# A change to a kernel

A Trainium2 kernel in raw Bass. Each change is traced through the code before it is run; then its result is given, and at the end why.

## The inputs

From the reference program:

~~~python
kernel_name = 'mk_conv_seq_d2_conv_nchw512_6b88d6'
~~~

The reference program's inputs, by name, type and shape:

~~~text
x: float32 [8, 512, 32, 32]
L0_conv_gn_weight: float32 [512]
L0_conv_gn_bias: float32 [512]
L0_conv_qkv_w: float32 [1536, 512]
L0_conv_qkv_b: float32 [1536]
L0_conv_out_w: float32 [512, 512]
L0_conv_out_b: float32 [512]
L1_conv_w_qkv: float32 [1536, 512, 1, 1]
L1_conv_w_dw: float32 [1536, 1, 5, 5]
L1_conv_w_pw: float32 [1536, 8, 1, 1]
L1_conv_w_proj: float32 [512, 1024, 1, 1]
~~~

## The kernel

This version passes the check below. Parts that the changes do not touch are left out, as marked.

~~~python
from contextlib import ExitStack
import numpy as np
import concourse.bass as bass
from concourse import mybir
P = 128
F32 = mybir.dt.float32
F32R = mybir.dt.float32r
ALU = mybir.AluOpType
ACT = mybir.ActivationFunctionType
AX_X = mybir.AxisListType.X
NB, C, H, W = 8, 512, 32, 32
L = H * W
CB = C // P
NHEAD, CH = 8, 64
PAIRS = NHEAD // 2
QB = L // P
GN_EPS = 1e-5
TAPS = 5
PAD = TAPS // 2
HP = H + 2 * PAD
DIM = 8
HEADS_SET = P // DIM
SETS = C // P
BLOCKS = 3 * SETS
ATT_EPS = 1e-15
HALF = 512
UNITS = NHEAD * QB
NW = P + HEADS_SET
FILL_FIRST, FILL_LAST = 21, 9
QK_AT = (6, 8, 10, 12)
RING = 4
TAP_STEPS = TAPS * TAPS
CONV_STEPS = TAP_STEPS + 1
CHAIN = [1 if i < 3 else (0 if i % 2 else 1) for i in range(TAP_STEPS)]
CHUNK = [6, 5, 5, 5, 5]
def layer1_chunks():
    chunks = []
    for m in range(BLOCKS + 1):
        j, t = divmod(m, 3)
        window = [[] for _ in CHUNK]
        if t != 2 and m < BLOCKS:
            window[1].append(("P1", m + 1, 0))
            window[3].append(("P1", m + 1, 1))
        if t == 1:
            window[0] += [("PW", m - 1, 0), ("PW", m - 1, 1), ("TK", j, 0)]
            window[1] += [("TK", j, 1)]
            if m > 1:
                window[2] += [("TB", 1, j - 1, h) for h in range(2)]
            window[4] += [("TV", j, 0), ("TV", j, 1)]
        if t == 2:
            window[0] += [("VK", 0, j)]
            window[1] += [("NUM", 0, j, 0), ("NUM", 0, j, 1)]
            window[2] += [("NUM", 0, j, 2), ("PW", m - 1, 0)]
            window[3] += [("PW", m - 1, 1)]
            if m + 1 < BLOCKS:
                window[2].insert(1, ("P1", m + 1, 0))
                window[3].insert(0, ("P1", m + 1, 1))
            window[4] += [("TB", 0, j, h) for h in range(2)]
        if t == 0 and m > 0:
            last = m == BLOCKS
            window[0] += [("PW", m - 1, 0), ("PW", m - 1, 1)]
            window[2] += [("VK", 1, j - 1)]
            window[3] += [("NUM", 1, j - 1, 0)]
            window[4] += [("NUM", 1, j - 1, 1), ("NUM", 1, j - 1, 2)]
            if last:
                window[4] += [("TB", 1, j - 1, h) for h in range(2)]
        for r, groups in enumerate(window):
            lo = sum(CHUNK[:r])
            steps = [("CONV", m, i) for i in range(lo, lo + CHUNK[r])] if m < BLOCKS else []
            if groups or steps:
                chunks.append((groups, steps))
    return chunks
GROUPS = ("P1", "MEAN", "VAR", "V", "QK", "PW", "TK", "TV", "VK", "NUM", "TB", "AV", "SPREAD", "PROJ", "OUT")
BY_VECTOR = ("VK", "NUM", "PROJ", "OUT")
def timeline(l0, l1, l2):
    chunks = layer1_chunks() if l1 else []
    done, out = [0], []
    def add(groups, steps):
        steps, late = list(steps), []
        per = -(-len(steps) // max(1, len(groups)))
        for g in groups:
            out.append(g)
            part, steps = steps[:per], steps[per:]
            out.extend(part[:1])
            out.extend(late)
            late = [("COPY", g)] if g[0] in BY_VECTOR else []
            out.extend(part[1:])
        out.extend(steps[:1] + late + steps[1:])
    def take(upto):
        groups, steps = [], []
        while done[0] < min(upto, len(chunks)):
            groups += chunks[done[0]][0]
            steps += chunks[done[0]][1]
            done[0] += 1
        return groups, steps
    if l1:
        out += [("P1", 0, 0), ("P1", 0, 1)]
    if l0:
        out.append(("STATS",))
    first = [("PROJ", i) for i in range(2 * CB)] if l2 else []
    if l0:
        first.insert(min(1, len(first)), ("MEAN",))
        first.insert(min(3, len(first)), ("VAR",))
        first += [("V", i) for i in range(QB)] + [("QK", 0, t, h) for t in (1, 0) for h in range(2)]
    fill = FILL_FIRST if l0 else 13
    for i, step in enumerate(first):
        g, s = take((i + 1) * fill // len(first))
        add([step] + g, s)
    if l0:
        out += [("SPLIT", 0), ("S", 0), ("MAX", 0), ("EXP", 0)]
        rest = len(chunks) - done[0] - FILL_LAST
        begun = done[0]
        span = 2 * QB
        for n in range(UNITS):
            g, s = take(begun + (n + 1) * rest // UNITS if l1 else 0)
            nxt = n + 1 < UNITS
            j, at = divmod(n, span)
            if j + 1 < PAIRS and at in QK_AT:
                r = QK_AT.index(at)
                g = [("QK", j + 1, 1 - r // 2, r % 2)] + g
            c = n // 4
            scaling = [[("RECIP", c - 1)], [("WIDE", c - 1)], [("SPREAD", c - 1)], [("NORM", c - 1)]][n % 4] if c else []
            k = len(s) // 2
            if nxt and at == span - 1:
                out += [("T", n), ("SPLIT", j + 1), ("AV", c), ("COPY", ("AV", c))]
                add(g, s[:k])
                out += [("S", n + 1), ("MAX", n + 1)] + scaling + [("EXP", n + 1)] + s[k:]
                continue
            if nxt:
                out.append(("S", n + 1))
            add(g[:len(g) // 2], s[:k])
            if nxt:
                out.append(("MAX", n + 1))
            add(g[len(g) // 2:], s[k:-1])
            out += scaling
            if n % 4 == 0 and at > 0:
                out.append(("AV", c - 1))
            if nxt:
                out.append(("EXP", n + 1))
            if n % 4 == 0 and at > 0:
                out.append(("COPY", ("AV", c - 1)))
            out += s[-1:]
            out.append(("T", n))
        c = UNITS // 4 - 1
        out += [("AV", c), ("COPY", ("AV", c)), ("RECIP", c), ("WIDE", c)]
        for i in range(2 * CB):
            if i == CB - 2:
                out += [("SPREAD", c), ("NORM", c)]
            g, s = take(done[0] + 1 if i % 2 else 0)
            add([("OUT", i)] + g, s)
    while done[0] < len(chunks):
        g, s = take(done[0] + 1)
        add(g, s)
    return out
def build(nc, x, w0qk, w0v, w0out, w1, wproj, pw, dw, gnw, gnb, qk_bias, v_bias, out_bias,
          identity, block_mask, head_mask, ones, out):
    FLAGS = [(True, False, False), (True, True, False), (True, True, True), (False, True, True), (False, False, True)]
    BEGIN, SECOND, STEADY, DRAIN, END = FLAGS
    STEPS = {f: timeline(*f) for f in FLAGS}
    INDEX = {}
    for f, steps in STEPS.items():
        INDEX[f] = {s: i for i, s in enumerate([s for s in steps if s[0] in GROUPS])}
    G0, G2 = len(INDEX[BEGIN]), len(INDEX[END])
    G1 = len(INDEX[SECOND]) - G0
    assert len(INDEX[STEADY]) == G0 + G1 + G2 and G0 % 2 == 0 and G1 % 2 == 0 and G2 % 2 == 0
    x1_dram = nc.dram_tensor("x1_dram", (NB, C, L), F32, kind="Internal").ap()
    ctx = ExitStack()
    with ctx:
        def sb(name, shape, dt=F32):
            return ctx.enter_context(nc.sbuf_tensor(name, shape, dt))
        def psum(name, shape):
            return ctx.enter_context(nc.psum_tensor(name, shape, F32))
        def sem(name):
            return ctx.enter_context(nc.semaphore(name))
        class Signal:
            def __init__(self, name, l0, l1, l2=0, by=1):
                self.sem, self.l0, self.l1, self.l2, self.by = sem(name), l0, l1, l2, by
            def value(self, it, n):
                if isinstance(it, int):
                    k = self.l0 * min(it, NB) + self.l1 * min(max(it - 1, 0), NB) + self.l2 * max(it - 2, 0)
                    return (k + n) * self.by
                return it * ((self.l0 + self.l1 + self.l2) * self.by) + (n - self.l1 - 2 * self.l2) * self.by
        def positive(v):
            return not (isinstance(v, int) and v <= 0)
        w_small = sb("w_small", [P, CB, C])
        w0qk_sb = sb("w0qk_sb", [P, CB, 2, P])
        w1_sb = sb("w1_sb", [P, CB, 3, P])
        pw_dense = sb("pw_dense", [P, BLOCKS, DIM])
        pw_bd = sb("pw_bd", [P, BLOCKS, P])
        dw_sb = sb("dw_sb", [P, BLOCKS, TAPS * TAPS])
        gnw_sb = sb("gnw_sb", [P, CB])
        gnb_sb = sb("gnb_sb", [P, CB])
        qkb_sb = sb("qkb_sb", [P, PAIRS, 2])
        vb_sb = sb("vb_sb", [P, PAIRS])
        outb_sb = sb("outb_sb", [P, CB])
        outb2 = sb("outb2", [P, CB])
        ident = sb("ident", [P, P])
        bdmask = sb("bdmask", [P, P])
        hmask = sb("hmask", [P, HEADS_SET])
        mean_w = sb("mean_w", [P, P])
        u = sb("u", [P, CB, L])
        qk_raw = sb("qk_raw", [P, 2, L])
        q_st = sb("q_st", [P, 2, L], F32R)
        k_st = sb("k_st", [P, 2, 2, L], F32R)
# ... lines 205 to 231 left out
        wproj_sb = pt[:, :, :, :].rearrange("p a b c -> p (a b c)").rearrange("p (b n) -> p b n", b=2 * SETS)
        part = [probs[i // 2][:, i % 2 * HALF:(i % 2 + 1) * HALF] for i in range(RING)]
        scores = [psum(f"scores{i}", [P, L]) for i in range(2)]
        pt_ps = psum("pt_ps", [P, QB, P])
# ... lines 236 to 251 left out
        emptied = [Signal(f"emptied{i}", G0 // 2, G1 // 2, G2 // 2) for i in range(2)]
        scores_full = Signal("scores_full", UNITS, 0)
        max_done = Signal("max_done", UNITS, 0)
        bias_done = Signal("bias_done", UNITS, 0)
        exp_done = Signal("exp_done", UNITS, 0)
        pt_full = Signal("pt_full", UNITS, 0)
        pt_copied = Signal("pt_copied", UNITS, 0)
        inv_done = Signal("inv_done", UNITS // 4, 0)
        wide_done = Signal("wide_done", UNITS // 4, 0)
        norm_done = Signal("norm_done", UNITS // 4, 0)
        high_done = Signal("high_done", 2 * PAIRS, 0)
        low_done = Signal("low_done", 2 * PAIRS, 0)
# ... lines 264 to 272 left out
        def products(f, it, step):
            return product.value(it, INDEX[f][step] + 1)
        def copies(f, it, *steps):
            last = {}
            for g in sorted(INDEX[f][s] for s in steps):
                last[g % 2] = g
            return [(b, emptied[b].value(it, g // 2 + 1)) for b, g in last.items()]
        block = ctx.enter_context(nc.Block())
        @block.sync
        def _(sp):
# ... lines 283 to 286 left out
            def load_x(it):
                src = x[bass.ds(it, 1)] if not isinstance(it, int) else x[it:it + 1]
                sp.dma_start(u[:], src.rearrange("a (k p) t -> p (a k) t", p=P)).then_inc(x_in.sem, 16)
            def load_x_again(it):
                src = x[bass.ds(it, 1)] if not isinstance(it, int) else x[it:it + 1]
                sp.dma_start(x1[:], src.rearrange("a (k p) t -> p (a k) t", p=P)).then_inc(x_again_in.sem, 16)
            def load_w0qk(j):
                sp.dma_start(w0qk_sb[:], w0qk[j]).then_inc(w0qk_in.sem, 16)
            def load_w1(j):
                sp.dma_start(w1_sb[:], w1[j]).then_inc(w1_in.sem, 16)
# ... lines 297 to 301 left out
            def image(t, i):
                return t[i:i + 1] if isinstance(i, int) else t[bass.ds(i, 1)]
            def iteration(it, f, more):
                l0, l1, l2 = f
                last_image = it - 2 if isinstance(it, int) else sp.snap(it - 2)
                if l2:
# ... lines 308 to 311 left out
                    for i in range(2 * CB):
                        if i >= RING or f == END:
                            sp.wait_ge(out_sent[i % RING].sem, out_sent[i % RING].value(it, i // RING))
                        ob, h = divmod(i, 2)
                        src = image(x1_dram, last_image)[:, ob * P:(ob + 1) * P, h * HALF:(h + 1) * HALF]
                        sp.dma_start(part[i % RING], src.rearrange("a p t -> (a p) t")).then_inc(res_in[i % RING].sem, 16)
                loads = []
                if l0:
                    loads.append((("V", QB - 1), "w0out", 0))
                    loads += [(("QK", j, 0, 1), "w0qk", j + 1) for j in range(PAIRS) if j + 1 < PAIRS or more]
                    if l1:
                        loads.append((("P1", BLOCKS - 1, 1), "x", 0))
                    else:
                        load_x_again(it)
                if l1:
                    loads += [(("P1", 3 * j + 2, 1), "w1", j + 1) for j in range(SETS) if j + 1 < SETS or l0]
                for user, what, j in sorted(loads, key=lambda load: INDEX[f][load[0]]):
                    if what == "x":
                        for which, count in copies(f, it, user):
                            sp.wait_ge(emptied[which].sem, count)
                        load_x_again(it)
                        continue
                    sp.wait_ge(product.sem, products(f, it, user))
                    if what == "w0out":
# ... lines 336 to 338 left out
                    else:
                        load_w0qk(j % PAIRS)
                        if j == PAIRS:
                            load_x(it + 1)
                if l1:
                    if l0:
                        sp.wait_ge(product.sem, products(f, it, ("AV", UNITS // 4 - 1)))
                    elif l2:
                        sp.wait_ge(product.sem, products(f, it, ("PROJ", 2 * CB - 1)))
                    sp.dma_start(wproj_sb[:], wproj).then_inc(wproj_in.sem, 16)
                if l0:
                    if more:
                        for which, count in copies(f, it, ("OUT", 2 * CB - 1)):
                            sp.wait_ge(emptied[which].sem, count)
                        sp.dma_start(w_small[:], w0v).then_inc(w0v_in.sem, 16)
# ... lines 354 to 361 left out
        def _(pe):
# ... lines 363 to 371 left out
            def group(it, f, step):
# ... lines 373 to 376 left out
                kind = step[0]
                if kind in ("MEAN", "VAR"):
                    pe.wait_ge(stats_done.sem, stats_done.value(it, 1 if kind == "MEAN" else 2))
                    rhs = mv[:, 0:1] if kind == "MEAN" else gn[:, 1:2]
                    last = mm(b[:, 0:1], mean_w[:], rhs, start=True, stop=True)
                elif kind == "V":
# ... lines 383 to 386 left out
                    for k in range(CB):
                        last = mm(b[:], u[:, k, tb * P:(tb + 1) * P], w_small[:, k, :],
                                  start=(k == 0), stop=(k == CB - 1))
                elif kind == "QK":
                    _, j, t, h = step
                    if t == 1 and h == 0:
                        pe.wait_ge(w0qk_in.sem, w0qk_in.value(it, j + 1))
                    for k in range(CB):
                        last = mm(b[:], w0qk_sb[:, k, t, :], u[:, k, h * HALF:(h + 1) * HALF],
                                  start=(k == 0), stop=(k == CB - 1))
                elif kind == "AV":
                    c = step[1]
                    j = c // 4
                    pe.wait_ge(pt_copied.sem, pt_copied.value(it, 4 * c + 4))
                    if c == 0:
                        for which, count in copies(f, it, ("V", QB - 2), ("V", QB - 1)):
                            pe.wait_ge(emptied[which].sem, count)
                    for kb in range(QB):
                        for hd in range(2):
                            last = mm(b[hd * CH:(hd + 1) * CH, 0:2 * P],
                                      vy[:, j + 1, kb * P + hd * CH:kb * P + (hd + 1) * CH],
                                      pt[:, hd, kb, :], start=(kb == 0), stop=(kb == QB - 1))
                elif kind == "SPREAD":
                    c = step[1]
                    pe.wait_ge(wide_done.sem, wide_done.value(it, c + 1))
                    for q in range(2):
                        last = nc.tensor.transpose(b[:, q * P:(q + 1) * P],
                                                   inv_wide[:, 2 * q:2 * q + 2, :].rearrange("p a c -> p (a c)"),
                                                   ident[:])
                elif kind == "OUT":
                    h, ob = divmod(step[1], CB)
                    if step[1] == 0:
                        pe.wait_ge(w0out_in.sem, w0out_in.value(it, 1))
                    if ob == 0:
                        pe.wait_ge(norm_done.sem, norm_done.value(it, UNITS // 4 - 2 * (1 - h)))
                    for j in range(PAIRS):
                        last = mm(b[:], w_small[:, j, ob * P:(ob + 1) * P], vy[:, j, h * HALF:(h + 1) * HALF],
                                  start=(j == 0), stop=(j == PAIRS - 1))
                elif kind == "P1":
                    _, m, h = step
                    j, t = divmod(m, 3)
                    if h == 0 and t == 0:
                        pe.wait_ge(w1_in.sem, w1_in.value(it, j + 1))
                    if h == 0 and m == 0:
                        for i in range(2):
                            pe.wait_ge(emptied[i].sem, emptied[i].value(it, 0))
                    for k in range(CB):
                        last = mm(b[:], w1_sb[:, k, t, :], x1[:, k, h * HALF:(h + 1) * HALF],
                                  start=(k == 0), stop=(k == CB - 1))
                elif kind == "PW":
                    _, m, h = step
                    if h == 0:
# ... lines 439 to 442 left out
                    else:
                        for i in range(4):
                            tb = 4 * h + i
                            last = mm(b[:, i * P:(i + 1) * P], a[:, tb * P:(tb + 1) * P], pw_bd[:, m, :],
                                      start=True, stop=True)
                elif kind in ("TK", "TV"):
                    _, j, h = step
                    for which, count in copies(f, it, ("P1", 3 * j + (1 if kind == "TK" else 2), h)):
                        pe.wait_ge(emptied[which].sem, count)
                    for i in range(4):
                        tb = 4 * h + i
                        last = nc.tensor.transpose(b[:, i * P:(i + 1) * P], kv_raw[:, tb * P:(tb + 1) * P], ident[:])
                elif kind == "VK":
                    _, s, j = step
                    if s == 0:
                        for which, count in copies(f, it, *[(kind, j, h) for kind in ("TK", "TV") for h in range(2)]):
                            pe.wait_ge(emptied[which].sem, count)
                    else:
                        for which, count in copies(f, it, *[("PW", 3 * j + t, h) for t in (1, 2) for h in range(2)]):
                            pe.wait_ge(emptied[which].sem, count)
                    for tb in range(QB):
                        last = mm(b[:, 0:P + 1], k_t[:, tb, :], v_t[:, tb, :], start=(tb == 0), stop=(tb == QB - 1))
                elif kind == "NUM":
                    _, s, j, g3 = step
                    if g3 == 0:
                        for which, count in copies(f, it, ("VK", s, j), *[("P1" if s == 0 else "PW", 3 * j, h) for h in range(2)]):
                            pe.wait_ge(emptied[which].sem, count)
                    q = q_orig if s == 0 else q_agg
                    for i, tb in enumerate(range(3 * g3, min(QB, 3 * g3 + 3))):
                        last = mm(b[:, i * NW:(i + 1) * NW], q[:, tb * P:(tb + 1) * P], vk[:], start=True, stop=True)
                elif kind == "TB":
                    _, s, j, h = step
                    for which, count in copies(f, it, *[("NUM", s, j, g3) for g3 in ((0, 1) if h == 0 else (2,))]):
                        pe.wait_ge(emptied[which].sem, count)
                    for i in range(4):
                        last = nc.tensor.transpose(b[:, i * P:(i + 1) * P], num_t[:, 4 * h + i, :], ident[:])
                elif kind == "PROJ":
                    ob, h = divmod(step[1], 2)
                    if step[1] == 0:
                        pe.wait_ge(wproj_in.sem, wproj_in.value(it, 0))
                        if not f[1]:
                            for i in range(2):
                                pe.wait_ge(emptied[i].sem, emptied[i].value(it, 0))
# ... lines 486 to 489 left out
            def iteration(it, f):
                for step in STEPS[f]:
                    if step[0] in GROUPS:
                        group(it, f, step)
                    elif step[0] == "S":
# ... lines 495 to 500 left out
                        for h in range(2):
                            for part in range(2):
                                last = mm(scores[hd][:, h * HALF:(h + 1) * HALF], q_st[:, hd, qb * P:(qb + 1) * P],
                                          k_st[:, hd, part, h * HALF:(h + 1) * HALF],
                                          start=(part == 0), stop=(part == 1))
                        last.then_inc(scores_full.sem, 1)
                    elif step[0] == "T":
# ... lines 508 to 521 left out
        def _(act):
            act.wait_ge(const_in, 16 * 11)
            def fn(dst, src, func, **kw):
                return nc.scalar.activation(dst, src, func, **kw)
            def iteration(it, f):
                for step in STEPS[f]:
                    kind = step[0]
                    g = INDEX[f].get(step)
                    if kind == "EXP":
                        n = step[1]
                        act.wait_ge(max_done.sem, max_done.value(it, n + 1))
                        fn(exp_bias[:, n % 4:n % 4 + 1], neg_max[:, n % 4:n % 4 + 1], ACT.Copy, scale=CH ** -0.5)\
                            .then_inc(bias_done.sem, 1)
                        act.wait_ge(bias_done.sem, bias_done.value(it, n + 1))
                        if n < 2 and f[2]:
                            for sent in out_sent[2 * n:2 * n + 2]:
                                act.wait_ge(sent.sem, sent.value(it, 2 * CB // RING))
# ... lines 539 to 542 left out
                    elif kind == "T":
                        n = step[1]
                        act.wait_ge(pt_full.sem, pt_full.value(it, n + 1))
                        fn(pt[:, n % 2, :, n // 2 % 2 * P:(n // 2 % 2 + 1) * P], pt_ps[:], ACT.Copy)\
                            .then_inc(pt_copied.sem, 1)
                    elif kind == "WIDE":
                        c = step[1]
                        act.wait_ge(inv_done.sem, inv_done.value(it, c + 1))
                        fn(inv_wide[:], inv_sum[:, c % 2, :].unsqueeze(2).broadcast_to((P, 4, CH)), ACT.Copy)\
                            .then_inc(wide_done.sem, 1)
                    elif kind == "COPY" and step[1][0] == "AV":
                        c = step[1][1]
                        g = INDEX[f][step[1]]
                        act.wait_ge(product.sem, products(f, it, step[1]))
                        fn(vy[:, c // 4, c % 4 * 2 * P:(c % 4 + 1) * 2 * P], bank[g % 2][:, 0:2 * P], ACT.Copy)\
                            .then_inc(emptied[g % 2].sem, 1)
                    elif kind == "SPREAD":
                        c = step[1]
                        act.wait_ge(product.sem, products(f, it, step))
                        if positive(norm_done.value(it, c)):
                            act.wait_ge(norm_done.sem, norm_done.value(it, c))
                        fn(inv_q[:], bank[g % 2][:, 0:2 * P], ACT.Copy).then_inc(emptied[g % 2].sem, 1)
                    elif kind == "VAR":
                        act.wait_ge(affine_done.sem, affine_done.value(it, 1))
                        for k in range(CB):
# ... lines 568 to 570 left out
                    elif kind == "V":
                        act.wait_ge(product.sem, products(f, it, step))
                        tb = step[1]
                        fn(vy[:, 1:PAIRS + 1, tb * P:(tb + 1) * P],
                           bank[g % 2][:].rearrange("p (j c) -> p j c", j=PAIRS), ACT.Copy)\
                            .then_inc(emptied[g % 2].sem, 1)
                    elif kind == "QK":
                        _, j, t, h = step
                        act.wait_ge(product.sem, products(f, it, step))
                        fn(qk_raw[:, t, h * HALF:(h + 1) * HALF], bank[g % 2][:], ACT.Identity,
                           bias=qkb_sb[:, j, t:t + 1]).then_inc(emptied[g % 2].sem, 1)
                    elif kind == "SPLIT":
                        j = step[1]
                        if positive(scores_full.value(it, 2 * QB * j)):
                            act.wait_ge(scores_full.sem, scores_full.value(it, 2 * QB * j))
                        for which, count in copies(f, it, *[("QK", j, t, h) for t in range(2) for h in range(2)]):
                            act.wait_ge(emptied[which].sem, count)
                        for hd in range(2):
# ... lines 589 to 592 left out
                        for hd in range(2):
                            act.wait_ge(low_done.sem, low_done.value(it, 2 * j + hd + 1))
                            fn(k_st[CH:P, hd, 1, :], k_st[0:CH, hd, 1, :].bitcast(F32), ACT.Copy)\
                                .then_inc(twice_done.sem, 1)
                    elif kind == "P1":
                        _, m, h = step
                        t = m % 3
                        act.wait_ge(product.sem, products(f, it, step))
                        if m == BLOCKS - 1 and f[0]:
                            act.wait_ge(x1_sent.sem, x1_sent.value(it, 0))
                        if m >= 3:
# ... lines 604 to 608 left out
                        fn(dst[:, h * HALF:(h + 1) * HALF], src, ACT.Copy if t == 2 else ACT.Relu)\
                            .then_inc(emptied[g % 2].sem, 1)
                    elif kind in ("PW", "TK", "TV", "TB"):
                        act.wait_ge(product.sem, products(f, it, step))
                        src = bank[g % 2][:]
                        h = step[-1]
                        cols = slice(h * HALF, (h + 1) * HALF)
                        src3 = src.rearrange("p (a b) -> p a b", b=P)
                        what = step[1] % 3 if kind == "PW" else {"TK": 1, "TV": 2, "TB": 3}[kind]
                        if what == 0:
                            last = fn(q_agg[:, cols], src, ACT.Relu)
# ... lines 620 to 625 left out
                        last.then_inc(emptied[g % 2].sem, 1)
                    elif step[0] == "COPY" and step[1][0] == "PROJ":
                        i = step[1][1]
                        ob, h = divmod(i, 2)
                        for which, count in copies(f, it, step[1]):
                            act.wait_ge(emptied[which].sem, count)
                        dst = out[bass.ds(it - 2, 1)] if not isinstance(it, int) else out[it - 2:it - 1]
                        dst = dst[:, ob * P:(ob + 1) * P, h * HALF:(h + 1) * HALF]
                        act.dma_start(dst.rearrange("a p t -> (a p) t"), part[i % RING])\
                            .then_inc(out_sent[i % RING].sem, 16)
                    elif step == ("COPY", ("OUT", 2 * CB - 1)):
                        for which, count in copies(f, it, ("OUT", 2 * CB - 2), ("OUT", 2 * CB - 1)):
                            act.wait_ge(emptied[which].sem, count)
                        dst = x1_dram[bass.ds(it, 1)] if not isinstance(it, int) else x1_dram[it:it + 1]
                        act.dma_start(dst.rearrange("a (k p) t -> p (a k) t", p=P), x1[:]).then_inc(x1_sent.sem, 16)
                if not f[0] and f[2]:
                    for sent in out_sent:
                        act.wait_ge(sent.sem, sent.value(it, 2 * CB // RING))
# ... lines 644 to 650 left out
        def _(pool):
            pool.wait_ge(setup_dve, 1)
            with pool.Fori(0, NB) as it:
                pool.wait_ge(var_done.sem, it + 1)
                nc.gpsimd.tensor_tensor(gn[:, 3:4], gn[:, 4:5], gn[:, 5:6], ALU.pow).then_inc(std_done.sem, 1)
        @block.vector
        def _(dve):
# ... lines 658 to 668 left out
            dve.wait_ge(setup_pe, 1)
            v.tensor_tensor(outb2[:], scores[0][:, 0:CB], outb_sb[:], ALU.add).then_inc(setup_dve, 1)
            dve.wait_ge(setup_dve, 3)
            def iteration(it, f):
                links = [0]
                def link(ins):
                    links[0] += 1
                    ins.then_inc(link_done.sem, 1)
                    dve.wait_ge(link_done.sem, link_done.value(it, links[0]))
                for step in STEPS[f]:
                    if step[0] in BY_VECTOR or step[0] == "COPY" and step[1][0] not in BY_VECTOR:
                        continue
                    if step[0] == "COPY":
                        step = step[1]
                    kind = step[0]
                    g = INDEX[f].get(step)
                    if kind == "MAX":
                        n = step[1]
                        dve.wait_ge(scores_full.sem, scores_full.value(it, n + 1))
                        v.tensor_reduce(neg_max[:, n % 4:n % 4 + 1], scores[n % 2][:], AX_X, ALU.max, negate=True)\
                            .then_inc(max_done.sem, 1)
                    elif kind == "CONV":
                        _, m, i = step
                        if i == 0:
                            for which, count in copies(f, it, ("P1", m, 0), ("P1", m, 1)):
                                dve.wait_ge(emptied[which].sem, count)
                        full = acc[m % 2]
                        at = m * CONV_STEPS + i
                        if i == TAP_STEPS:
                            dve.wait_ge(conv_step.sem, conv_step.value(it, at))
                            v.tensor_tensor(full[:], full[:], side[:], ALU.add).then_inc(conv_step.sem, 1)
                            continue
                        dst = (full, side)[CHAIN[i]]
                        ty, tx = divmod(i, TAPS)
# ... lines 703 to 705 left out
                        if before:
                            dve.wait_ge(conv_step.sem, conv_step.value(it, m * CONV_STEPS + before[-1] + 1))
                            v.scalar_tensor_tensor(dst[:], src, wt, dst[:], ALU.mult, ALU.add)\
                                .then_inc(conv_step.sem, 1)
                        else:
# ... lines 711 to 713 left out
                            elif m >= 2:
                                dve.wait_ge(product.sem, products(f, it, ("PW", m - 2, 1)))
                            v.tensor_scalar(dst[:], src, wt, None, ALU.mult).then_inc(conv_step.sem, 1)
                    elif kind == "STATS":
                        dve.wait_ge(x_in.sem, x_in.value(it, 1))
                        for i in range(2 * CB):
# ... lines 720 to 722 left out
                        v.bn_aggr(mv[:], bn6[:].rearrange("p a b -> p (a b)")).then_inc(stats_done.sem, 1)
                    elif kind == "MEAN":
                        dve.wait_ge(product.sem, products(f, it, step))
                        ps = bank[g % 2][:, 0:1]
                        link(v.tensor_tensor(gn[:, 0:1], mv[:, 0:1], ps, ALU.subtract))
                        v.tensor_copy(gn[:, 2:3], ps).then_inc(emptied[g % 2].sem, 1)
                        v.tensor_scalar(gn[:, 1:2], gn[:, 0:1], gn[:, 0:1], mv[:, 1:2], ALU.mult, ALU.add)\
                            .then_inc(stats_done.sem, 1)
                    elif kind == "VAR":
                        dve.wait_ge(product.sem, products(f, it, step))
                        for which, count in copies(f, it, ("MEAN",)):
                            dve.wait_ge(emptied[which].sem, count)
                        v.tensor_scalar(gn[:, 4:5], bank[g % 2][:, 0:1], GN_EPS, None, ALU.add)\
                            .then_inc(var_done.sem, 1)
                        dve.wait_ge(std_done.sem, std_done.value(it, 1))
# ... lines 738 to 740 left out
                        v.tensor_tensor(gn_nb[:], gnb_sb[:], gn_nb[:], ALU.subtract).then_inc(affine_done.sem, 1)
                    elif kind == "SPLIT":
                        j = step[1]
                        for hd in range(2):
# ... lines 745 to 748 left out
                            v.tensor_tensor(q_st[CH:P, hd, :], qk_raw[rows, 0, :],
                                            q_st[0:CH, hd, :].bitcast(F32), ALU.subtract).then_inc(low_done.sem, 1)
                    elif kind == "RECIP":
                        c = step[1]
                        dve.wait_ge(exp_done.sem, exp_done.value(it, 4 * c + 4))
                        v.reciprocal(inv_sum[:, c % 2, :], row_sum[:, 4 * c % 16:4 * c % 16 + 4])\
                            .then_inc(inv_done.sem, 1)
                    elif kind == "NORM":
                        c = step[1]
                        for which, count in copies(f, it, ("AV", c), ("SPREAD", c)):
                            dve.wait_ge(emptied[which].sem, count)
                        y = vy[:, c // 4, c % 4 * 2 * P:(c % 4 + 1) * 2 * P]
                        v.tensor_tensor(y, y, inv_q[:], ALU.mult).then_inc(norm_done.sem, 1)
                    elif kind == "VK":
                        dve.wait_ge(product.sem, products(f, it, step))
                        ps = bank[g % 2]
                        v.tensor_tensor(vk[:, 0:P], ps[:, 0:P], bdmask[:], ALU.mult)
                        v.tensor_scalar(vk[:, P:NW], hmask[:], ps[:, P:P + 1], None, ALU.mult)\
                            .then_inc(emptied[g % 2].sem, 1)
                    elif kind == "NUM":
                        _, s, j, g3 = step
                        dve.wait_ge(product.sem, products(f, it, step))
                        nb = min(QB, 3 * g3 + 3) - 3 * g3
                        ps = bank[g % 2][:, 0:nb * NW].rearrange("p (a b) -> p a b", b=NW)
                        d = [den[:, g % 2, i, 0:nb * HEADS_SET].rearrange("p (a b) -> p a b", b=HEADS_SET)
                             for i in range(2)]
                        link(v.tensor_scalar(d[0], ps[:, :, P:NW], ATT_EPS, None, ALU.add))
                        link(v.reciprocal(d[1], d[0]))
                        v.tensor_tensor(num_t[:, 3 * g3:3 * g3 + nb, :].rearrange("p a (h c) -> p a h c", c=DIM),
                                        ps[:, :, 0:P].rearrange("p a (h c) -> p a h c", c=DIM),
                                        d[1].unsqueeze(3).broadcast_to((P, nb, HEADS_SET, DIM)), ALU.mult)\
                            .then_inc(emptied[g % 2].sem, 1)
                    elif kind == "PROJ":
                        i = step[1]
                        ob, h = divmod(i, 2)
                        dve.wait_ge(product.sem, products(f, it, step))
                        dve.wait_ge(res_in[i % RING].sem, res_in[i % RING].value(it, i // RING + 1))
                        v.tensor_tensor(part[i % RING], bank[g % 2][:], part[i % RING], ALU.add)\
                            .then_inc(emptied[g % 2].sem, 1)
                    elif kind == "OUT":
                        h, ob = divmod(step[1], CB)
                        dve.wait_ge(product.sem, products(f, it, step))
# ... lines 791 to 793 left out
                        v.scalar_tensor_tensor(x1[:, ob, cols], bank[g % 2][:], outb2[:, ob:ob + 1],
                                               x1[:, ob, cols], ALU.add, ALU.add).then_inc(emptied[g % 2].sem, 1)
                assert links[0] == (LINKS0 if f[0] else 0) + (LINKS1 if f[1] else 0), links
            iteration(0, BEGIN)
# ... lines 798 to 802 left out
def kernel(x, L0_conv_gn_weight, L0_conv_gn_bias, L0_conv_qkv_w, L0_conv_qkv_b, L0_conv_out_w, L0_conv_out_b,
# ... lines 804 to 806 left out
    def lay(a):
        return np.ascontiguousarray(a)
    def per_block(a):
        return lay(np.asarray(a).reshape(-1, P).T)
    x, qkv_w, qkv_b = np.asarray(x), np.asarray(L0_conv_qkv_w), np.asarray(L0_conv_qkv_b)
    w_t = qkv_w.T.reshape(CB, P, 3, PAIRS, P)
    order = np.arange(3 * C).reshape(SETS, HEADS_SET, 3, DIM).transpose(0, 2, 1, 3).reshape(-1)
    w1 = np.asarray(L1_conv_w_qkv).reshape(3 * C, C)[order].reshape(SETS, 3, P, CB, P)
    arrays = {
        "x": lay(x.reshape(NB, C, L)),
# ... lines 817 to 820 left out
        "wproj": lay(np.asarray(L1_conv_w_proj).reshape(C, 2 * C).T.reshape(2 * SETS, P, C).transpose(1, 0, 2)),
        "pw": lay(np.asarray(L1_conv_w_pw).reshape(3 * C, DIM)[order].reshape(BLOCKS, HEADS_SET, DIM, DIM)
                  .transpose(1, 3, 0, 2).reshape(P, BLOCKS, DIM)),
        "dw": lay(np.asarray(L1_conv_w_dw).reshape(3 * C, TAPS * TAPS)[order].reshape(BLOCKS, P, -1)
                  .transpose(1, 0, 2)),
        "gnw": per_block(L0_conv_gn_weight),
# ... lines 827 to 836 left out
    args = {n: nc.dram_tensor(f"in_{n}", a.shape, F32, kind="ExternalInput").ap() for n, a in arrays.items()}
    out = nc.dram_tensor("out_0", (NB, C, L), F32, kind="ExternalOutput").ap()
    build(nc, out=out, **args)
    r = run_bass_kernel_spmd(nc, [{f"in_{n}": a for n, a in arrays.items()}], core_ids=[0])
    return r.results[0]["out_0"].reshape(NB, C, H, W)
~~~

## The check

Each version is built for the chip and then run in the instruction-level simulator with its race detector on. The run must end, and the outputs must be finite and agree with the reference within bounds. A version can fail by a data race, a semaphore race, a deadlock, NaN or inf, wrong values, a read of memory that it has not written, or a refusal by the build. The simulator fills memory that was never written with NaN and refuses most reads of bytes that still belong to an earlier tile. The race detector takes semaphore waits and drains, with what follows from them, as order. Queue order serves between TensorE's matmuls and transposes, except in the row-tile case below; on another engine it does not order a compute instruction's write after an earlier compute instruction's read, whatever the distance. It also counts as data races, when nothing orders them, two engines on one PSUM bank and 32-partition quadrant, reads included; two matmuls from different row tiles of one tiling mode into one bank and quadrant; and two Pool instructions in which different Q7 cores both read or both write the same 16 partitions, the cores being counted from each operand's start partition. A wait on an engine's compute instruction covers its earlier compute instructions. Most reads of SBUF or PSUM bytes last written under another tensor's name are refused, padding included.

## Change 1, to the kernel above

~~~diff
--- before.py
+++ after.py
@@ -26,7 +26,6 @@
 HALF = 512
 UNITS = NHEAD * QB
 NW = P + HEADS_SET
-FILL_FIRST, FILL_LAST = 21, 9
 QK_AT = (6, 8, 10, 12)
 RING = 4
 TAP_STEPS = TAPS * TAPS
@@ -72,86 +71,94 @@
     return chunks
 GROUPS = ("P1", "MEAN", "VAR", "V", "QK", "PW", "TK", "TV", "VK", "NUM", "TB", "AV", "SPREAD", "PROJ", "OUT")
 BY_VECTOR = ("VK", "NUM", "PROJ", "OUT")
+WORK = {"P1": (16, 0), "MEAN": (1, 1), "VAR": (1, 2), "V": (16, 0), "QK": (16, 0), "PW": (4, 0), "TK": (2, 0),
+        "TV": (2, 0), "VK": (8, 0), "NUM": (4, 0), "TB": (2, 0), "AV": (18, 0), "SPREAD": (1, 0), "PROJ": (32, 0),
+        "OUT": (16, 0), "S": (4, 0), "T": (4, 0), "MAX": (0, 5), "STATS": (0, 22), "SPLIT": (0, 21),
+        "NORM": (0, 2), "RECIP": (0, 1), "CONV": (0, 5.5)}
+COPY_WORK = {"VK": 2, "NUM": 5, "PROJ": 3, "OUT": 3, "AV": 0}
+def work(step):
+    return (0, COPY_WORK[step[1][0]]) if step[0] == "COPY" else WORK.get(step[0], (0, 0))
 def timeline(l0, l1, l2):
-    chunks = layer1_chunks() if l1 else []
-    done, out = [0], []
-    def add(groups, steps):
-        steps, late = list(steps), []
-        per = -(-len(steps) // max(1, len(groups)))
-        for g in groups:
-            out.append(g)
-            part, steps = steps[:per], steps[per:]
-            out.extend(part[:1])
-            out.extend(late)
-            late = [("COPY", g)] if g[0] in BY_VECTOR else []
-            out.extend(part[1:])
-        out.extend(steps[:1] + late + steps[1:])
-    def take(upto):
-        groups, steps = [], []
-        while done[0] < min(upto, len(chunks)):
-            groups += chunks[done[0]][0]
-            steps += chunks[done[0]][1]
-            done[0] += 1
-        return groups, steps
-    if l1:
-        out += [("P1", 0, 0), ("P1", 0, 1)]
+    main = []
     if l0:
-        out.append(("STATS",))
+        main.append(("STATS",))
     first = [("PROJ", i) for i in range(2 * CB)] if l2 else []
     if l0:
         first.insert(min(1, len(first)), ("MEAN",))
         first.insert(min(3, len(first)), ("VAR",))
         first += [("V", i) for i in range(QB)] + [("QK", 0, t, h) for t in (1, 0) for h in range(2)]
-    fill = FILL_FIRST if l0 else 13
-    for i, step in enumerate(first):
-        g, s = take((i + 1) * fill // len(first))
-        add([step] + g, s)
+    main += first
     if l0:
-        out += [("SPLIT", 0), ("S", 0), ("MAX", 0), ("EXP", 0)]
-        rest = len(chunks) - done[0] - FILL_LAST
-        begun = done[0]
         span = 2 * QB
+        main += [("SPLIT", 0), ("S", 0), ("MAX", 0), ("EXP", 0)]
         for n in range(UNITS):
-            g, s = take(begun + (n + 1) * rest // UNITS if l1 else 0)
-            nxt = n + 1 < UNITS
             j, at = divmod(n, span)
+            c = n // 4
+            scaling = (("RECIP", "WIDE", "SPREAD", "NORM")[n % 4], c - 1)
+            if at == span - 1 and n + 1 < UNITS:
+                main += [("T", n), ("SPLIT", j + 1), ("AV", c), ("S", n + 1), ("MAX", n + 1),
+                         scaling, ("EXP", n + 1)]
+                continue
+            if n + 1 < UNITS:
+                main.append(("S", n + 1))
             if j + 1 < PAIRS and at in QK_AT:
                 r = QK_AT.index(at)
-                g = [("QK", j + 1, 1 - r // 2, r % 2)] + g
-            c = n // 4
-            scaling = [[("RECIP", c - 1)], [("WIDE", c - 1)], [("SPREAD", c - 1)], [("NORM", c - 1)]][n % 4] if c else []
-            k = len(s) // 2
-            if nxt and at == span - 1:
-                out += [("T", n), ("SPLIT", j + 1), ("AV", c), ("COPY", ("AV", c))]
-                add(g, s[:k])
-                out += [("S", n + 1), ("MAX", n + 1)] + scaling + [("EXP", n + 1)] + s[k:]
-                continue
-            if nxt:
-                out.append(("S", n + 1))
-            add(g[:len(g) // 2], s[:k])
-            if nxt:
-                out.append(("MAX", n + 1))
-            add(g[len(g) // 2:], s[k:-1])
-            out += scaling
+                main.append(("QK", j + 1, 1 - r // 2, r % 2))
+            if n + 1 < UNITS:
+                main.append(("MAX", n + 1))
+            if c > 0:
+                main.append(scaling)
             if n % 4 == 0 and at > 0:
-                out.append(("AV", c - 1))
-            if nxt:
-                out.append(("EXP", n + 1))
-            if n % 4 == 0 and at > 0:
-                out.append(("COPY", ("AV", c - 1)))
-            out += s[-1:]
-            out.append(("T", n))
+                main.append(("AV", c - 1))
+            if n + 1 < UNITS:
+                main.append(("EXP", n + 1))
+            main.append(("T", n))
         c = UNITS // 4 - 1
-        out += [("AV", c), ("COPY", ("AV", c)), ("RECIP", c), ("WIDE", c)]
+        main += [("AV", c), ("RECIP", c), ("WIDE", c)]
         for i in range(2 * CB):
             if i == CB - 2:
-                out += [("SPREAD", c), ("NORM", c)]
-            g, s = take(done[0] + 1 if i % 2 else 0)
-            add([("OUT", i)] + g, s)
-    while done[0] < len(chunks):
-        g, s = take(done[0] + 1)
-        add(g, s)
-    return out
+                main += [("SPREAD", c), ("NORM", c)]
+            main.append(("OUT", i))
+    beside = []
+    if l1:
+        beside = [("P1", 0, 0), ("P1", 0, 1)]
+        for groups, steps in layer1_chunks():
+            per = -(-len(steps) // max(1, len(groups)))
+            for g in groups:
+                beside.append(g)
+                beside += steps[:per]
+                steps = steps[per:]
+            beside += steps
+    out, spent, late = [], [0.0, 0.0], []
+    def emit(step):
+        nonlocal late
+        copies, after = late, step[0] == "CONV"
+        if late and late[0][1][0] == "AV" and step[0] not in GROUPS + ("S", "T", "NONE"):
+            copies = []
+        else:
+            late = []
+        order = [step] + copies if after else copies + [step]
+        for s in order:
+            out.append(s)
+            for i in range(2):
+                spent[i] += work(s)[i]
+        if step[0] in BY_VECTOR or step[0] == "AV":
+            late = [("COPY", step)]
+    everything = main + beside
+    total = [sum(work(s)[i] for s in everything) for i in range(2)]
+    total[1] += sum(COPY_WORK[s[0]] for s in everything if s[0] in BY_VECTOR)
+    i = 0
+    for k, step in enumerate(main):
+        while i < len(beside) and (spent[1] * total[0] < spent[0] * total[1] or beside[i][0] == "P1" and i < 2):
+            if beside[i][0] == "TB" and step[0] == "PROJ":
+                break
+            emit(beside[i])
+            i += 1
+        emit(step)
+    for step in beside[i:]:
+        emit(step)
+    emit(("NONE",))
+    return out[:-1]
 def build(nc, x, w0qk, w0v, w0out, w1, wproj, pw, dw, gnw, gnb, qk_bias, v_bias, out_bias,
           identity, block_mask, head_mask, ones, out):
     FLAGS = [(True, False, False), (True, True, False), (True, True, True), (False, True, True), (False, False, True)]
~~~

### Trace

1. The diff, in order.
- `FILL_FIRST, FILL_LAST = 21, 9` is removed, and with it the fixed chunk quotas.
- `WORK`, `COPY_WORK` and `work` are added. They are estimates of TensorE and VectorE load and touch no memory.
- `timeline` builds `main` (layer 0 and PROJ) and `beside` (layer 1). This sets the order of every engine, the group index `g`, the bank `g % 2` and the `emptied`/`product` values.
- `emit` places a `COPY` after its group. The merge loop picks from `beside` by comparing `spent` with `total`, with one exception for TB against PROJ.
- No shape, buffer or operand changes.

2. Is every step still present exactly once? AV: n = 4, 8, 12 in each of 4 spans gives 12, three span ends give 3, the tail gives 1, so 16. SPREAD: n = 6..62 step 4 gives 15, plus 1. NORM includes n = 15, 31, 47 through `scaling`, with `n % 4 == 3`. QK(j+1) gives 4 for each of 3 pairs. `G0`, `G1` and `G2` therefore keep their values.

3. Could a copy come after the group that needs its bank? Group g+2 needs group g's copy. In `emit`, a pending copy precedes any step except CONV, and after a CONV it follows immediately. An AV copy is held only while `step[0] not in GROUPS + ("S", "T", "NONE")`. Thus each copy precedes the next group. `("NONE",)` flushes the tail and `out[:-1]` removes only it. That closes.

4. Attention order. n = 4: S5, MAX5, RECIP0, AV0, EXP5, COPY AV0, T4. AV0 precedes T4, whose copy overwrites `pt`, and ACT waits on `pt_full` for T4, behind AV0 on TensorE. n = 15: T15, SPLIT1, AV3, COPY AV3, S16, MAX16, NORM2, EXP16. AV3 waits for `pt_copied` 16, given by T15. n = 63: NORM14, T63, then AV15, RECIP15, WIDE15, OUT0. OUT4 needs NORM15, placed before OUT2. No fault here.

5. Could P1(11,1) fall after OUT0? SP reloads `x1` only after that P1, and OUT adds into `x1`. SECOND is the tightest case. TensorE total: 1330 main + 704 beside = 2034. VectorE total: 501 + 1852 = 2353. At OUT0 just before P1(11,1), TensorE has 128 + 1 + 84 = 213 left, fraction 0.1047. VectorE has 26 + 198 + 34 = 258 left, fraction 0.1096. The while condition means that VectorE's remaining fraction is the larger, so P1(11,1) is still emitted before OUT0. STEADY gives 213/2290 = 0.093 against 258/2377 = 0.1085, also before. That closes.

6. Could TB overwrite what PROJ reads? `if beside[i][0] == "TB" and step[0] == "PROJ": break` holds it back. MEAN and VAR sit among the first PROJ steps, when `beside` is far from its first TB in block 2. That closes too.

7. What does SP need while PROJ runs? With `l2`, SP first issues all eight residual loads. For i = 4..7 it executes `sp.wait_ge(out_sent[i % RING].sem, out_sent[i % RING].value(it, i // RING))`, so i = 6 needs the output DMA of PROJ2 and i = 7 that of PROJ3. Only afterwards does it reach `loads`, where `w1` for set 1 is sent after P1(2,1). TensorE at P1(3,0) executes `pe.wait_ge(w1_in.sem, w1_in.value(it, j + 1))`, here value(it, 2). P1(3,0) must therefore not precede PROJ2 or PROJ3 in TensorE order.

8. The old order in DRAIN (False, True, True): `fill = 13`, taking (i+1)*13//8 chunks. P1(3,0) lies in chunk 12 (block 2, window 2), taken only when the count reaches 13, at PROJ7. PROJ3 was long past.

9. The new order in STEADY at P1(3,0). `beside` has spent 132 on TensorE: six P1 = 96, PW 8, TK 4, TV 4, VK 8, NUM 12. Its VectorE spending is 65 CONV = 357.5, VK 2 and three NUM copies 15, together 374.5. With k PROJs, emission needs 374.5 + 25 + 3k < 1.038 (134 + 32k), so k is above 8. All PROJs precede it, and that case is sound.

10. The new order in DRAIN. `main` is only PROJ0..7. total[0] = 256 + 704 = 960; total[1] = 24 + 1852 = 1876; ratio 1.954.
- Before PROJ0: P1(0,0) and P1(0,1) spend 32, so convolution steps run at once. P1(1,0) and P1(1,1) raise TensorE to 64, worth 125, and 23 CONV steps make 126.5. The loop stops in block 0.
- Before PROJ2, with two PROJs spent: just before P1(3,0), TensorE is 132 + 64 = 196, worth 383.0. VectorE is at most 374.5 + 6 = 380.5. The condition holds, narrowly, and P1(3,0) is emitted.
- Earlier states in that same loop: before NUM(0,0,2), 364.5 < 375.2; before NUM(0,0,1), 348.5 < 367.4; before VK(0,0), 292 < 343.9. None stops it.
- The first TB comes later, in block 2 window 4, so the break does not hold P1(3,0) back.

11. Does the narrow margin matter? If the loop had stopped there, the next check, before PROJ3, has three PROJs: 374.5 + 9 = 383.5 against 1.954 × 228 = 445.6. P1(3,0) would still precede PROJ3, and SP's i = 7 needs PROJ3. The finding does not rest on 2.5 units.

12. The cycle in DRAIN: TensorE stands at P1(3,0) waiting for `w1_in`. SP stands at i = 6 waiting for `out_sent[2]`. That DMA is issued by ACT at COPY PROJ2, after VectorE's copy of product PROJ2, which TensorE has queued behind P1(3,0). No other printed line loads `w1` for set 1 in this iteration. TensorE's matmuls run in program order, as the Trainium skill's TensorE page says, so PROJ2 cannot overtake. Lines 308 to 311 and 798 to 802 are left out; the printed waits form the cycle wherever DRAIN runs.

13. Weighing: no race was found in the earlier iterations, and copies, banks and attention order close. The cycle in DRAIN is certain on every schedule, because each engine's program is fixed. The forecast is a hang in the iteration that drains layer 1, between `w1_in` and `out_sent`.

Verdict before the run: it deadlocks (chance of passing: 6 in 100).

### Result

The version deadlocked.

~~~text
DeadlockException: Deadlock detected!
simulate(): machine quiescent with 21 timeline(s) still parked — deadlock:
  Core 0: ACT waits for PE, PE waits for SP, SP waits for ACT.
  The program has branches, so an instruction said to be still to come may never run.
  Core 0: ACT is stuck at I-10317 (EventSemaphore, just before kernel.py:532): product (Sem120) is 1378 and must be >= 1379. PE I-6642 (Matmult, kernel.py:441) would add 1, but comes 3 instructions after I-6639, where PE is stuck; 109 more instructions would add to it.
  Core 0: PE is stuck at I-6639 (Matmult, kernel.py:441): w1_in (Sem108) is 464 and must be >= 480. SP I-277 (DMACopy, kernel.py:303) would add 16, but comes 2 instructions after I-273, where SP is stuck; 2 more instructions would add to it.
  Core 0: SP is stuck at I-273 (DMACopy, kernel.py:324): out_sent2 (Sem118) is 192 and must be >= 208. ACT I-10329 (DMACopy, kernel.py:641) would add 16, but comes 8 instructions after I-10317, where ACT is stuck; 3 more instructions would add to it.
  Core 0: PL is stuck at I-14937 (EventSemaphore): barrier_Pool_Activation_PE_DVE_SP_gather (Sem96) is 0 and must be >= 4. ACT I-14928 (Drain) would add 1
~~~

## Trying a fix

Step 12 found this cycle. `PE` lacks `w1_in` 480 for P1(3,0), `SP` lacks `out_sent2` 208 for residual i = 6, and `ACT` lacks `product` 1379, from P1(3,0), ahead of PROJ2's store. The merge must hold P1(3,0) until PROJ7, as the old order did.

~~~diff
--- before.py
+++ after.py
@@ -151,5 +151,5 @@
     for k, step in enumerate(main):
         while i < len(beside) and (spent[1] * total[0] < spent[0] * total[1] or beside[i][0] == "P1" and i < 2):
-            if beside[i][0] == "TB" and step[0] == "PROJ":
+            if (beside[i][0] == "TB" or beside[i][:2] == ("P1", 3)) and step[0] == "PROJ":
                 break
             emit(beside[i])
~~~

In DRAIN the loop now stops at P1(3,0) until all eight PROJs are emitted, so SP clears `out_sent` and reaches the `w1` load. The order inside `beside`, the group counts and the copy rule stay. STEADY already placed P1(3,0) after PROJ7, and SECOND has no PROJ, so neither moves. The remaining risk is a fault in the rest of DRAIN or in END, which the hang hid. Chance of passing: 88 in 100.

The patched version passed the check.

The run confirms that DRAIN and END now end cleanly in the simulator; the patched version was not run on a chip. The branch that calls `load_w1` is among the lines left out; the first message shows that load two instructions past SP's stop. The patch cures the cycle but orders more than needed. "The merge must hold P1(3,0) until PROJ7" is too strong: SP's last residual wait needs only PROJ3's store. The overlap of P1(3,0) and later steps with PROJ4 to PROJ7 is given up. SP's residual loop, ahead of `loads`, is another place to mend.

## Why change 1 failed

A group that waits for a load must not stand ahead, in TensorE's order or in that of the engine that copies its product, of the work that the loading queue's earlier waits need. The rule comes from the code's waits and the message. Before the change, DRAIN's `fill = 13` quota kept this order without stating it; load weights do not. A chip would hang too, since each engine's program and its semaphore waits are the same there.

The trace in hindsight. The trace's forecast was right, and by the real cause. Steps 7, 10 and 12 decided it.

Step 1 is false in "with one exception for TB against PROJ". The loop has a second, `beside[i][0] == "P1" and i < 2`, which step 10 silently uses to emit P1(0,0) while nothing is yet spent; P1(0,1) passes the ordinary comparison too. Step 1's "the order of every engine" is too wide as well: the printed Pool loop does not read `STEPS`.

The first result settles the narrow margin of step 10: SP stands at i = 6, so P1(3,0) did precede PROJ2. It also settles that 308 to 311 and 798 to 802, left out in step 12, do not break the cycle. The message adds that ACT is held ahead of the store that step 12 names, at the product of P1(3,0), so ACT's own order holds that store back too.

The patched version states the order by name, so in DRAIN it no longer depends on the load weights.

To carry over. When a change reorders a static schedule by load weights, run the merge for every flag combination, the short drain ones included. Check each newly early group's DMA wait against what the loading queue must wait for before it issues that load.
